# A change to a kernel

A Trainium2 kernel in raw Bass. Each change is traced through the code before it is run; then its result is given, and at the end why.

## The inputs

From the reference program:

~~~python
kernel_name = 'mk_seq_preln_d1_jaxref_r8_549cf1'
_drawn_inputs = setup_inputs
def setup_inputs(seed: int=0):
    np.random.seed(seed)
    _w = jnp.asarray
    def _L0_attn_setup():
        import jax, jax.numpy as jnp
        import numpy as np
        EPS = 1e-05
        HEADS = 16
        DIM_HEAD = 64
        SCALE = DIM_HEAD ** (-0.5)
        def _layernorm(x, g, b):
            mu = jnp.mean(x, axis=-1, keepdims=True)
            var = jnp.var(x, axis=-1, keepdims=True)
            return (x - mu) * jax.lax.rsqrt(var + EPS) * g + b
        key = jax.random.key(seed)
        ks = jax.random.split(key, 4)
        b, n, dim = (2, 256, 128)
        inner = HEADS * DIM_HEAD
        x = jax.random.normal(ks[0], (b, n, dim), dtype=jnp.float32)
        Wq = jax.random.normal(ks[1], (dim, inner), dtype=jnp.float32) * dim ** (-0.5)
        Wkv = jax.random.normal(ks[2], (dim, 2 * DIM_HEAD), dtype=jnp.float32) * dim ** (-0.5)
        Wo = jax.random.normal(ks[3], (inner, dim), dtype=jnp.float32) * inner ** (-0.5)
        return {'x': x, 'ln1_g': jnp.ones((dim,), jnp.float32), 'ln1_b': jnp.zeros((dim,), jnp.float32), 'Wq': Wq, 'Wkv': Wkv, 'Wo': Wo, 'ln2_g': jnp.ones((dim,), jnp.float32), 'ln2_b': jnp.zeros((dim,), jnp.float32)}
    _L0_attn_in = _L0_attn_setup()
    def _L0_ffn_setup():
        import jax, jax.numpy as jnp
        import numpy as np
        H = 128
        F = 512
        E = 8
        TOP_K = 2
        B, S = (1, 256)
        key = jax.random.key(seed)
        k0, k1, k2, k3 = jax.random.split(key, 4)
        hidden_states = jax.random.normal(k0, (B, S, H), dtype=jnp.float32)
        gate_w = jax.random.normal(k1, (E, H), dtype=jnp.float32) * 0.02
        gate_up_w = jax.random.normal(k2, (E, 2 * F, H), dtype=jnp.float32) * 0.02
        down_w = jax.random.normal(k3, (E, H, F), dtype=jnp.float32) * 0.02
        return {'hidden_states': hidden_states, 'gate_w': gate_w, 'gate_up_w': gate_up_w, 'down_w': down_w}
    _L0_ffn_in = _L0_ffn_setup()
    _d = {'L0_attn_x': _L0_attn_in['x'], 'L0_attn_ln1_g': _L0_attn_in['ln1_g'], 'L0_attn_ln1_b': _L0_attn_in['ln1_b'], 'L0_attn_Wq': _L0_attn_in['Wq'], 'L0_attn_Wkv': _L0_attn_in['Wkv'], 'L0_attn_Wo': _L0_attn_in['Wo'], 'L0_attn_ln2_g': _L0_attn_in['ln2_g'], 'L0_attn_ln2_b': _L0_attn_in['ln2_b'], 'L0_ffn_gate_w': _L0_ffn_in['gate_w'], 'L0_ffn_gate_up_w': _L0_ffn_in['gate_up_w'], 'L0_ffn_down_w': _L0_ffn_in['down_w']}
    _x0 = _d['L0_attn_x']
    _d['L0_attn_x'] = jax.random.normal(jax.random.fold_in(jax.random.key(seed), 1), (4, 512, 128), dtype=_x0.dtype)
    del _x0
    return _d
def setup_inputs(seed=0):
    import zlib
    import numpy as np
    out = dict(_drawn_inputs(seed))
    spreads = {'L0_attn_ln1_g': (1.0, 0.2),
     'L0_attn_ln1_b': (0.0, 0.1),
     'L0_attn_ln2_g': (1.0, 0.2),
     'L0_attn_ln2_b': (0.0, 0.1)}
    factors = {'L0_ffn_gate_w': 8.0, 'L0_ffn_gate_up_w': 8.0, 'L0_ffn_down_w': 8.0}
    for name, (base, spread) in spreads.items():
        noise = np.random.default_rng([zlib.crc32(name.encode()), seed]).standard_normal(out[name].shape)
        drawn = base * np.exp(spread * noise) if base else spread * noise
        out[name] = jnp.asarray(drawn.astype(out[name].dtype))
    for name, factor in factors.items():
        out[name] = (out[name] * factor).astype(out[name].dtype)
    return out
~~~

## The kernel

This version passes the check below. Parts that the changes do not touch are left out, as marked.

~~~python
from contextlib import ExitStack
import concourse.bass as bass
from concourse import mybir
F32 = mybir.dt.float32
F32R = mybir.dt.float32r
U32 = mybir.dt.uint32
ALU = mybir.AluOpType
ACT = mybir.ActivationFunctionType
AX_X = mybir.AxisListType.X
P = 128
HEADS = 16
DH = 64
EPS = 1e-5
UH = 8
UP = UH // 2
JT = 4
# ... lines 17 to 19 left out
RAW_SLOTS = 5
def attention_schedule(units):
    slots, lead = UH * JT, MAX_LEAD
    placed = []
    def place(slot, order, kind, u, a):
        placed.append((slot, order, (kind, u, a)))
    for n, kind in enumerate(IN_STEPS):
        place(FIRST_V_AT if kind in ("V", "VC") else -1000 + n, 4, kind, 0, 0)
        for b in range(1, units // 2):
            place(2 * slots * (b - 1) + IN_AT[n] + (LATER if b == 1 else 0), 4, kind, b, 0)
    for n, kind in enumerate(AFTER_STEPS):
        for b in range(units // 2 - 1):
            at = AFTER_AT if b < units // 2 - 2 else LATE_AFTER_AT
            place(2 * slots * (b + 1) + at[n], 4, kind, b, 0)
    for pair in range(units * UP):
        u, p = divmod(pair, UP)
        at = (-30, -13, *FIRST_Q_AT)[pair] if pair < 4 else 8 * pair - 19 - lead
# ... lines 37 to 42 left out
    for n in range(units * slots):
        u, a = divmod(n, slots)
        place(n, 0, "EXP", u, a)
        place(n - 15 if n < 12 else (n - 12) // 2 if n < 32 else n - 16 - lead, 1, "MAX", u, a)
    for n, (head, _) in enumerate(shifts(units)):
        place(FIRST_SHIFT_AT[n] if n < 2 else JT * head - lead + 1, 3, "SHIFT", n, 0)
    for u in range(units):
        after = slots * (u + 1)
        if u < units - 1:
            place(after + SUM_AT[0], 5, "SUM", u, 0)
            place(after + SUM_AT[1], 5, "SUM", u, 1)
            place(after + RECIP_AT[4], 5, "RSPLIT", u, 0)
# ... lines 55 to 62 stand in the diff
                place(start, 6, "SUM", u, half)
                for c in range(4):
                    place(start + 1 + c, 6, "RECIP", u, 4 * half + c)
                place(start + 5, 6, "RSPLIT", u, half)
# ... lines 67 to 74 stand in the diff
MAX_LEAD = 6
IN_STEPS = ("STAT0", "APPLY0", "XT", "XL", "K", "KL", "V", "VC")
IN_AT = (5, 14, 18, 18, 21, 22, 25, 26)
AFTER_AT = (29, 30, 33, 43, 51, 52, 54, 54, 55, 57, 58, 60, 61, 63)
LATE_AFTER_AT = (29, 30, 33, 41, 44, 46, 47, 48, 49, 50, 52, 54, 55, 57)
PV_AT = (6, 8, 9, 11)
NORM_AT = (14, 17, 19, 22)
# ... lines 82 to 85 left out
FIRST_Q_AT = (-3, 3)
# ... lines 87 to 93 left out
SLOT = P * JT
ROW = P + 2
# ... lines 96 to 98 left out
def kernel_body(nc, x, ln1_g, ln1_b, wq, wkv, wo, ln2_g, ln2_b, gate_wT, gate_upT, downT,
                              eye, head_rows, sum_rows, low_parts, lower, out):
    NB, S, D = x.shape
    T = NB * S
    TPB = S // P
    E = gate_wT.shape[1]
    F = gate_upT.shape[2] // 2
    FC = F // P
    UNITS = NB * HEADS // UH
    PAIRS = HEADS // 2
    SCALE = float(DH) ** -0.5
# ... lines 110 to 123 stand in the diff
    last_unit = UNITS - 1
    with ExitStack() as whole:
        def sb(stack, name, shape, dt=F32):
            return stack.enter_context(nc.sbuf_tensor(name, shape, dt))
        def ps(stack, name, shape):
            return stack.enter_context(nc.psum_tensor(name, shape, F32))
        def sem(name):
            return whole.enter_context(nc.semaphore(name))
        ident = sb(whole, "ident", [P, P])
# ... lines 133 to 144 left out
        before = sb(whole, "before", [P, P])
# ... lines 146 to 154 left out
        over = sb(whole, "over", [P, TPB])
# ... lines 156 to 170 left out
        tile_e = sb(whole, "tile_e", [P, MORE])
        tile_j = sb(whole, "tile_j", [P, MORE])
        tile_at = sb(whole, "tile_at", [P, 2, MORE], U32)
# ... lines 174 to 216 left out
        def link(dve, ins):
            ins.then_inc(dve_own, 1)
            count["dve"] += 1
            dve.wait_ge(dve_own, count["dve"])
# ... lines 221 to 224 left out
        def ln_moments(dve, tile):
            for t in range(TPB):
                last = nc.vector.bn_stats(stats[:, t, :], tile[:, t, :])
            link(dve, last)
            for t in range(TPB):
                last = nc.vector.bn_aggr(moments[:, t, :], stats[:, t, :])
            last.then_inc(ln_stats, 1)
        def ln_rsqrt(pool, twice=False):
            scale, add = (1.0 + EPS, EPS * EPS) if twice else (1.0, EPS)
# ... lines 234 to 237 left out
        def ln_apply(dve, dst, src):
            count["ln"] += 1
            dve.wait_ge(ln_rstd, count["ln"])
            for t in range(TPB):
                last = nc.vector.tensor_scalar(dst[:, t, :], src[:, t, :], moments[:, t, 0:1], rstd[:, t:t + 1],
# ... lines 243 to 247 left out
        def after_tensor(pe, kind, b, bank):
            if kind == "YT":
                pe.wait_ge(y_ready, b + 1)
                for t in range(TPB):
                    last = nc.tensor.transpose(bank[:, t * P:(t + 1) * P], yT[:, t * P:(t + 1) * P], ident[:, :])
                last.then_inc(y_turned, 1)
            if kind == "X3T":
                pe.wait_ge(x3_ready, b + 1)
                for t in range(TPB):
                    last = nc.tensor.transpose(bank[:, t * P:(t + 1) * P], xr[:, 0, t, 0:P], ident[:, :])
                last.then_inc(x3_turned, 1)
            if kind == "LOGIT":
# ... lines 260 to 262 left out
                for t in range(TPB):
                    last = nc.tensor.matmul(bank[:, t * E:(t + 1) * E], x3T[:, t * P:(t + 1) * P], gw[:, :],
                                            start=True, stop=True)
                last.then_inc(logit_mm, 1)
            if kind == "RANK":
# ... lines 268 to 272 left out
                last = nc.tensor.matmul(bank[:, 0:TPB * E], ones[:, :],
                                        upto[:, 0:TPB, :].rearrange("p t e -> p (t e)"), start=False, stop=True)
                if b == LB:
                    last = nc.tensor.matmul(bank[:, TPB * E:(TPB + 1) * E], ones[:, :], upto[:, TPB, :], start=True,
                                            stop=True)
                last.then_inc(rank_mm, 1)
        def after_scalar(act, kind, b, bank):
            if kind == "YT":
                act.wait_ge(y_turned, b + 1)
                nc.scalar.activation(z[:, :, :], bank[:, :].rearrange("p (t d) -> p t d", d=P),
                                     ACT.Copy).then_inc(z_ready, 1)
            if kind == "X3T":
                act.wait_ge(x3_turned, b + 1)
                nc.scalar.activation(x3T[:, :], bank[:, :], ACT.Copy).then_inc(x3T_ready, 1)
                act.wait_ge(x3_ready, b + 1)
                nc.scalar.activation(xr[:, 1, :, 0:P], xr[:, 0, :, 0:P], ACT.Copy).then_inc(x3_copied, 1)
# ... lines 289 to 291 left out
        def after_gpsimd(pool, kind, b):
            if kind in ("YSTAT", "XSTAT"):
                ln_rsqrt(pool)
            if kind == "YADD":
# ... lines 296 to 303 left out
                nc.gpsimd.tensor_tensor(tiles, tiles, z[:, :, :], ALU.add).then_inc(y_added, 1)
            if kind == "PLACE":
                if b == 0:
                    pool.wait_ge(rows_filled, 16 * FILLS)
# ... lines 308 to 318 left out
        def after_vector(dve, kind, b, bank):
# ... lines 320 to 334 left out
            if kind == "CHOOSE0":
# ... lines 336 to 338 left out
                nc.vector.tensor_tensor(pr[:, :, :], logits, most[:, :].unsqueeze(2).broadcast_to([P, TPB, E]),
                                        ALU.subtract).then_inc(logit_less, 1)
# ... lines 341 to 356 left out
            if kind == "CHOOSE4":
# ... lines 358 to 360 left out
                for n in range(TOP_K):
                    last = nc.vector.tensor_scalar(pick[:, n, :, :], cnt[:, :, :], float(n), None, ALU.is_equal)
# ... lines 363 to 367 left out
                for t in range(TPB):
                    last = nc.vector.tensor_tensor(upto[:, t + 1, :], upto[:, t, :], picked[:, t, :], ALU.add)
                    if t < TPB - 1:
                        link(dve, last)
                last.then_inc(picked_ready, 1)
# ... lines 373 to 399 left out
        def more_tiles(dve):
            link(dve, nc.vector.tensor_reduce(more[:, :], steps_more[:, :, :], AX_X, ALU.add))
            other = more[:, :].unsqueeze(1).broadcast_to([P, E, E])
            link(dve, nc.vector.tensor_tensor(cmp[:, 0, :, :], other, tri[:, :, :], ALU.mult))
            link(dve, nc.vector.tensor_reduce(more_upto[:, :], cmp[:, 0, :, :], AX_X, ALU.add))
            link(dve, nc.vector.tensor_tensor(more_upto[:, :], more_upto[:, :], more[:, :], ALU.add))
            link(dve, nc.vector.tensor_tensor(passed[:, :, :], more_upto[:, :].unsqueeze(1).broadcast_to([P, MORE, E]),
                                              places[:, 0, :].unsqueeze(2).broadcast_to([P, MORE, E]), ALU.is_le))
            link(dve, nc.vector.tensor_reduce(tile_e[:, :], passed[:, :, :], AX_X, ALU.add))
            link(dve, nc.vector.tensor_tensor(passed[:, :, :], passed[:, :, :],
                                              more[:, :].unsqueeze(1).broadcast_to([P, MORE, E]), ALU.mult))
            link(dve, nc.vector.tensor_reduce(tile_j[:, :], passed[:, :, :], AX_X, ALU.add))
# ... lines 412 to 420 stand in the diff
            n = q % 4
            sp.dma_start(wgu_raw[n][:, :], gate_up_rows[gate_up_at, :]).then_inc(gu_in[n], 16)
            sp.dma_start(wdn_raw[n][:, :, :],
                         down_rows[down_at, :].rearrange("(c p) n -> p c n", p=P)).then_inc(dn_in[n], 16)
        def load_first(sp, e):
            load_expert(sp, e, slice(e * P, (e + 1) * P), slice(e * F, (e + 1) * F))
        def split_gate_up(pool, q):
# ... lines 428 to 432 left out
            nc.gpsimd.tensor_tensor(wgul[m][:, :], wgu_raw[n][:, :], wguh[m][:, :].bitcast(F32),
                                    ALU.subtract).then_inc(w_split, 1)
        def split_down(pool, q):
# ... lines 436 to 439 left out
            nc.gpsimd.tensor_tensor(wdnl[m][:, :, :], wdn_raw[n][:, :, :], wdnh[m][:, :, :].bitcast(F32),
                                    ALU.subtract).then_inc(w_split, 1)
        with ExitStack() as att:
            q_hl = sb(att, "q_hl", [P, Q_SLOTS, S], F32R)
            q_hm = sb(att, "q_hm", [P, Q_SLOTS, S], F32R)
            gcol = sb(att, "gcol", [P, 1])
            bcol = sb(att, "bcol", [P, 1])
            xn = x3
            xnT = z[:, :, :].rearrange("p t d -> p (t d)")
            khh = sb(att, "khh", [P, 2, S], F32R)
            kly = sb(att, "kly", [P, 2, S], F32R)
            v = sb(att, "v", [P, 2, TPB, DH])
            wkh = sb(att, "wkh", [P, P], F32R)
# ... lines 453 to 460 stand in the diff
            fold = sb(att, "fold", [P, 2, S])
            psums = sb(att, "psums", [P, SUM_SLOTS, S])
            sumsel = sb(att, "sumsel", [P, 3, 32])
            headsel = sb(att, "headsel", [P, UP, P], F32R)
            rih = sb(att, "rih", [P, S], F32R)
# ... lines 466 to 478 stand in the diff
            q_ps = ps(att, "q_ps", [P, S])
            max_ps = ps(att, "max_ps", [P, 2, S])
            s_ps = ps(att, "s_ps", [P, 2, S])
            pv_ps = ps(att, "pv_ps", [P, S])
# ... lines 483 to 497 stand in the diff
                return head // UH == last_unit and head % UH in VECTOR_HEADS
            gpsimd_heads = [h for h in range(UNITS * UH) if not vector_sums(h)]
            vector_heads = [h for h in range(UNITS * UH) if vector_sums(h)]
            vec_sum = sem("vec_sum")
            def sums_done(eng, heads):
                eng.wait_ge(head_sum, sum(h < heads for h in gpsimd_heads))
                if any(h < heads for h in vector_heads):
                    eng.wait_ge(vec_sum, sum(h < heads for h in vector_heads))
            def recips(u, pair):
                return u + 1 + (u == last_unit and pair >= 2)
# ... lines 508 to 511 left out
            def _(sp):
                sp.dma_start(x1[:, 0:TPB, :], x_t[0]).then_inc(x1_in[0], 16)
                for dst, src in ((ident[:, :], eye), (gcol[:, :], ln1_g.rearrange("(p o) -> p o", o=1)),
                                 (bcol[:, :], ln1_b.rearrange("(p o) -> p o", o=1)),
                                 (hs_raw, head_rows), (sumsel[:, :, :], sum_rows), (low_rows[:, :], low_parts)):
                    sp.dma_start(dst, src).then_inc(consts_in, 16)
                sp.dma_start(wk_raw[:, 0:DH], wkv[:, 0:DH]).then_inc(wkv_in, 16)
# ... lines 519 to 525 stand in the diff
                                 (gw[:, :], gate_wT), (tri[:, :, :], lower)):
                    sp.dma_start(dst, src).then_inc(consts2_in, 16)
                for kind, u, a in steps:
                    if kind == "SHIFT":
                        head, heads = shift_heads[u]
                        sp.wait_ge(mrow_ready, u + 1)
                        if head >= Q_SLOTS:
                            sp.wait_ge(score_mm, (head + heads - Q_SLOTS) * JT)
# ... lines 534 to 536 left out
                        if u == 0:
                            sp.wait_ge(blank_set, 1)
# ... lines 539 to 545 left out
            def _(pool):
                nc.gpsimd.memset(minus_half[:, :], -0.5).then_inc(half_set, 1)
                pool.wait_ge(half_set, 1)
                def split(raw_ap, high, low, done):
                    link_pool(pool, nc.gpsimd.tensor_scalar(high, raw_ap, 1.0, 1.0, ALU.mult, ALU.mult))
                    nc.gpsimd.tensor_tensor(low, raw_ap, high.bitcast(F32), ALU.subtract).then_inc(done, 1)
                def set_constants(pool):
                    link_pool(pool, nc.gpsimd.memset(blank[:, :, :], 0.0))
                    nc.gpsimd.memset(blank[:, :, P + 1].bitcast(U32), NOWHERE).then_inc(blank_set, 1)
# ... lines 555 to 565 left out
                for kind, u, a in steps:
                    if kind == "STAT0":
                        ln_rsqrt(pool, twice=True)
                    if kind == "STAT0" and u == 0:
                        pool.wait_ge(wkv_in, 48)
                        split(wk_raw, wkh[:, :], wkl[:, :], wkv_split)
                        split(wv_raw, wvh[:, :], wvl[:, :], wkv_split)
                        pool.wait_ge(wq_in, 16)
                        for c in range(2):
                            half = slice(c * S, (c + 1) * S)
                            split(wq_raw[:, half], wqh[:, half], wql[:, half], wq_split)
                    if kind == "Q":
                        k = u * UP + a
                        pool.wait_ge(q_hi, 2 * (k + 1))
                        slots = slice(2 * k % Q_SLOTS, 2 * k % Q_SLOTS + 2)
                        nc.gpsimd.tensor_scalar(q_hm[0:DH, slots, :], q_hl[0:DH, slots, :].bitcast(F32),
                                                1.0, 1.0, ALU.mult, ALU.mult).then_inc(q_top, 1)
                        if k == 0:
# ... lines 584 to 591 stand in the diff
                        if not vector_sums(head):
                            done = gpsimd_heads.index(head)
                            pool.wait_ge(exp_done, (head + 1) * JT)
                            if done >= 1:
                                pool.wait_ge(head_sum, done)
                            nc.gpsimd.tensor_tensor(fold[:, :, :], prob[:, head % 4, 0:2, :],
                                                    prob[:, head % 4, 2:4, :], ALU.add).then_inc(prob_folded, 1)
                            pool.wait_ge(prob_folded, done + 1)
                            if head >= SUM_SLOTS:
                                pool.wait_ge(sum_mm, (head - SUM_SLOTS) // 4 + 1)
                            nc.gpsimd.tensor_tensor(psums[:, head % SUM_SLOTS, :], fold[:, 0, :], fold[:, 1, :],
                                                    ALU.add).then_inc(head_sum, 1)
                    if kind == "XL" and u >= 1:
                        pool.wait_ge(xh_ready, u + 1)
                        nc.gpsimd.tensor_tensor(xl[:, u % 2, :], xnT[:, :], xh[:, u % 2, :].bitcast(F32),
                                                ALU.subtract).then_inc(xl_ready, 1)
                    if kind in AFTER_STEPS:
                        after_gpsimd(pool, kind, u)
                    if kind == "WSPLIT":
                        pool.wait_ge(q_mm, UNITS * UP)
# ... lines 612 to 614 left out
            def _(dve):
                nc.vector.memset(kly[DH:DH + 1, :, :].bitcast(F32), 1.0).then_inc(ones_set, 1)
                for kind, u, a in steps:
# ... lines 618 to 625 left out
                    if kind == "XT":
# ... lines 627 to 632 left out
                        nc.vector.tensor_scalar(xnT[:, :], q_ps[:, :], gcol[:, :], bcol[:, :], ALU.mult,
                                                ALU.add).then_inc(xnT_sb, 1)
                    if kind == "XL" and b == 0:
                        dve.wait_ge(xh_ready, 1)
                        nc.vector.tensor_tensor(xl[:, 0, :], xnT[:, :], xh[:, 0, :].bitcast(F32),
                                                ALU.subtract).then_inc(xl_ready, 1)
                    if kind == "KL":
                        dve.wait_ge(kh_ready, b + 1)
                        nc.vector.tensor_tensor(kly[0:DH, b % 2, :], k_bank(b)[0:DH, :],
                                                khh[0:DH, b % 2, :].bitcast(F32),
                                                ALU.subtract).then_inc(kl_ready, 1)
                    if kind == "QLO":
                        for hd in range(2):
                            h = 2 * (u * UP + a) + hd
                            dve.wait_ge(q_hi, h + 1)
                            nc.vector.tensor_tensor(q_hl[DH:P, h % Q_SLOTS, :], q_ps[DH * hd:DH * hd + DH, :],
                                                    q_hl[0:DH, h % Q_SLOTS, :].bitcast(F32),
                                                    ALU.subtract).then_inc(q_lo, 1)
# ... lines 651 to 659 left out
                    if kind == "EXP" and a % JT == JT - 1 and vector_sums(u * UH + a // JT):
                        head = u * UH + a // JT
                        dve.wait_ge(exp_done, (head + 1) * JT)
                        dve.wait_ge(sum_mm, (head - SUM_SLOTS) // 4 + 1)
                        nc.vector.tensor_reduce(psums[:, head % SUM_SLOTS, :],
                                                prob[:, head % 4, :, :].rearrange("p j s -> p s j"), AX_X,
                                                ALU.add).then_inc(vec_sum, 1)
                    if kind == "RECIP":
                        half, n = divmod(a, 4)
# ... lines 669 to 676 stand in the diff
                    if kind == "RSPLIT":
                        if u >= 1:
                            dve.wait_ge(norm_mm, u * UP + 2 * a)
                        link(dve, nc.vector.tensor_copy(rih[:, :], rinv[:, :]))
                        nc.vector.scalar_tensor_tensor(out=rhl[:, :], in0=rih[:, :].bitcast(F32),
                                                       scalar=low_rows[:, 0:1], in1=rinv[:, :], op0=ALU.mult,
                                                       op1=ALU.add).then_inc(recip_done, 1)
                    if kind == "NORM":
# ... lines 685 to 700 stand in the diff
            def _(act):
                for kind, u, a in steps:
                    b = u
                    if kind == "XT":
                        act.wait_ge(xnT_sb, b + 1)
                        if b >= 2:
                            act.wait_ge(q_mm, (b - 1) * PAIRS)
                        nc.scalar.activation(xh[:, b % 2, :], xnT[:, :], ACT.Copy).then_inc(xh_ready, 1)
                    if kind == "K":
                        act.wait_ge(k_mm, b + 1)
                        nc.scalar.activation(khh[:, b % 2, :], k_bank(b)[:, :], ACT.Copy).then_inc(kh_ready, 1)
                    if kind == "VC":
                        act.wait_ge(v_mm, b + 1)
                        nc.scalar.activation(v[:, b % 2, :, :], q_ps[:, 0:TPB * DH].rearrange("p (t d) -> p t d", d=DH),
                                             ACT.Copy).then_inc(v_ready, 1)
# ... lines 716 to 722 left out
                    if kind == "QHI":
# ... lines 724 to 727 left out
                        for hd in range(2):
                            nc.scalar.activation(q_hl[0:DH, (2 * k + hd) % Q_SLOTS, :], q_ps[DH * hd:DH * hd + DH, :],
                                                 ACT.Copy).then_inc(q_hi, 1)
                    if kind == "EXP":
                        k = u * UH * JT + a
                        head, jt = divmod(k, JT)
                        act.wait_ge(score_mm, k + 1)
                        if k == 0:
# ... lines 736 to 742 stand in the diff
                                act.wait_ge(vec_sum, vector_heads.index(head - 4) + 1)
                            else:
                                act.wait_ge(prob_folded, gpsimd_heads.index(head - 4) + 1)
                        nc.scalar.activation(prob[:, head % 4, jt, :], s_ps[:, k % 2, :], ACT.Exp,
                                             scale=SCALE).then_inc(exp_done, 1)
                    if kind == "RAW":
                        k = u * UP + a
                        act.wait_ge(pv_mm, k + 1)
# ... lines 751 to 762 stand in the diff
                        if b >= 1:
                            act.wait_ge(y_turned, b)
                        nc.scalar.activation(yT[:, :], y_ps[:, :], ACT.Copy).then_inc(y_ready, 1)
                    if kind in AFTER_STEPS:
                        after_scalar(act, kind, b, q_ps)
            @block.tensor
            def _(pe):
                def product(dst, wh, wl, mh, ml, start, stop):
                    nc.tensor.matmul(dst, wh, mh, start=start, stop=False, skip_group_check=True)
                    nc.tensor.matmul(dst, wl, mh, start=False, stop=False, skip_group_check=True)
                    return nc.tensor.matmul(dst, wh, ml, start=False, stop=stop, skip_group_check=True)
# ... lines 774 to 780 left out
                for kind, u, a in steps:
# ... lines 782 to 786 left out
                    if kind == "XT":
                        pe.wait_ge(xn_ready, u + 1)
                        for t in range(TPB):
                            last = nc.tensor.transpose(q_ps[:, t * P:(t + 1) * P], xn[:, t, :], ident[:, :])
                        last.then_inc(x_turned, 1)
                    if kind == "K":
                        pe.wait_ge(xl_ready, u + 1)
                        if u == 0:
                            pe.wait_ge(wkv_split, 2)
                        product(k_bank(u)[:, :], wkh[:, :], wkl[:, :], xh[:, u % 2, :], xl[:, u % 2, :],
                                True, True).then_inc(k_mm, 1)
                    if kind == "V":
                        for t in range(TPB):
                            tile = slice(t * P, (t + 1) * P)
                            last = product(q_ps[:, t * DH:(t + 1) * DH], xh[:, u % 2, tile], xl[:, u % 2, tile],
                                           wvh[:, :], wvl[:, :], t == 0, t == TPB - 1)
                        last.then_inc(v_mm, 1)
                    if kind == "Q":
                        c = (u * UP + a) % PAIRS
                        if u == 0 and a == 0:
                            pe.wait_ge(wq_split, 2)
# ... lines 808 to 820 left out
                    if kind == "SHIFT":
# ... lines 822 to 824 left out
                        for t in range(TPB):
                            last = nc.tensor.transpose(q_ps[0:heads, t * P:(t + 1) * P],
                                                       rowmax[:, group % 2, t, i:i + heads],
                                                       ident[:, :])
                        last.then_inc(shift_mm, 1)
                    if kind == "EXP":
                        k = u * UH * JT + a
                        i, jt = divmod(a, JT)
                        if k == 0:
                            pe.wait_ge(ones_set, 1)
# ... lines 835 to 839 left out
                        if a % (2 * JT) == 0:
                            pe.wait_ge(q_top, u * UP + i // 2 + 1)
# ... lines 842 to 850 left out
                    if kind == "PV":
                        pair, jt = divmod(a, JT)
# ... lines 853 to 856 left out
                        if jt == 0 and k >= 1:
                            pe.wait_ge(raw_ready, k)
                        for hd in range(2):
                            head = 2 * k + hd
                            last = nc.tensor.matmul(pv_ps[DH * hd:DH * hd + DH, :], v[:, b % 2, jt, :],
                                                    prob[:, head % 4, jt, :], start=(jt == 0),
                                                    stop=(jt == JT - 1))
                        if jt == JT - 1:
                            last.then_inc(pv_mm, 1)
                    if kind == "SUM":
                        k = 2 * u + a
                        sums_done(pe, 4 * (k + 1))
                        if a == 0 and u >= 1:
                            pe.wait_ge(ao_ready, u * UP)
                        if a == 1 and u == last_unit:
                            pe.wait_ge(ao_ready, u * UP + 2)
                        for i in range(4):
                            last = nc.tensor.matmul(sum_ps[32 * i:32 * i + 32, :],
# ... lines 875 to 878 left out
                        last.then_inc(sum_mm, 1)
                    if kind == "NORM":
                        k = u * UP + a
                        pe.wait_ge(recip_done, recips(u, a))
                        if k >= 1:
                            pe.wait_ge(ao_ready, k)
                        nc.tensor.matmul(sum_ps[:, :], headsel[:, a, :], rhl[:, :], start=True,
                                         stop=True).then_inc(norm_mm, 1)
# ... lines 887 to 897 stand in the diff
            for m in range(1, E):
                for kept, name, shape in ((wguh, "wguh", [P, 2 * F]), (wgul, "wgul", [P, 2 * F]),
                                          (wdnh, "wdnh", [P, FC, P]), (wdnl, "wdnl", [P, FC, P])):
                    kept.append(sb(moe, f"{name}{m}", shape, F32R))
# ... lines 902 to 908 stand in the diff
            ha = sb(moe, "ha", [P, 3, S])
            hh = sb(moe, "hh", [P, 4, S], F32R)
            hl = sb(moe, "hl", [P, 4, S], F32R)
            eo = sb(moe, "eo", [P, 2, S])
            eow = sb(moe, "eow", [P, 2, TPB, P])
            part_in = [[wguh[1 + b][:, n * S:(n + 1) * S].bitcast(F32).rearrange("p (t d) -> p t d", d=P)
                        for n in range(TOP_K)] for b in range(NB)]
            gate_ps = ps(moe, "gate_ps", [P, 2, S])
            up_ps = ps(moe, "up_ps", [P, 2, S])
            down_ps = ps(moe, "down_ps", [P, 2, S])
            bank = ps(moe, "xt_ps", [P, S])
            turn_ps = ps(moe, "turn_ps", [P, S])
            names = """xt_mm xeh_ready xel_ready gate_mm up_mm gelu_done ha_ready hh_ready hl_ready
# ... lines 922 to 928 stand in the diff
            DOWN_LAG = 3
            def sent(eng, k):
                eng.wait_ge(parts_sent[k % 2], 16 * TPB * (k // 2 + 1))
            def down_done(eng, n):
                eng.wait_ge(down_mm, n + 1)
            block2 = moe.enter_context(nc.Block())
# ... lines 935 to 944 stand in the diff
                    if q >= 4:
# ... lines 946 to 967 stand in the diff
                for b in range(NB):
                    for n in range(TOP_K):
                        sp.dma_start(part_in[b][n], parts[n * T + b * S:n * T + (b + 1) * S, :].rearrange(
                            "(p t) d -> p t d", t=TPB)).then_inc(parts_in[b], 16)
                for b in range(NB):
                    sp.wait_ge(out_ready, b + 1)
                    sp.dma_start(out_t[b], x1[:, b * TPB:(b + 1) * TPB, :]).then_inc(out_sent, 16)
                sp.wait_ge(out_sent, 16 * NB)
            @block2.gpsimd
            def _(pool):
                def send(k):
                    pool.wait_ge(eow_ready, k + 1)
# ... lines 980 to 986 stand in the diff
                    after_gpsimd(pool, kind, LB)
                    if kind == "YSTAT":
                        split_gate_up(pool, 1)
                    if kind == "XSTAT":
# ... lines 991 to 1002 left out
            def _(dve):
                def x_low(k):
                    dve.wait_ge(xeh_ready, k + 1)
                    nc.vector.tensor_tensor(xel[:, k % 2, :], bank[:, :], xeh[:, k % 2, :].bitcast(F32),
                                            ALU.subtract).then_inc(xel_ready, 1)
                def low_part(n):
                    dve.wait_ge(hh_ready, n + 1)
                    nc.vector.tensor_tensor(hl[:, n % 4, :], ha[:, n % 3, :], hh[:, n % 4, :].bitcast(F32),
                                            ALU.subtract).then_inc(hl_ready, 1)
# ... lines 1012 to 1015 left out
                    nc.vector.tensor_copy(eo[:, k % 2, :], down_ps[:, k % 2, :]).then_inc(eo_ready, 1)
                def weigh(k):
                    dve.wait_ge(turn_mm, k + 1)
# ... lines 1019 to 1025 stand in the diff
                x_low(0)
                for n in range(NS):
                    k, fc = divmod(n, FC)
                    dve.wait_ge(gelu_done, n + 1)
# ... lines 1030 to 1032 left out
                    nc.vector.tensor_tensor(ha[:, n % 3, :], up_ps[:, n % 2, :], gl[:, n % 2, :],
                                            ALU.mult).then_inc(ha_ready, 1)
# ... lines 1035 to 1046 left out
                for b in range(NB):
# ... lines 1048 to 1050 left out
                    nc.vector.tensor_tensor(tiles, tiles, part_in[b][1], ALU.add).then_inc(out_ready, 1)
            @block2.scalar
            def _(act):
                def x_high(k):
# ... lines 1055 to 1057 left out
                    nc.scalar.activation(xeh[:, k % 2, :], bank[:, :], ACT.Copy).then_inc(xeh_ready, 1)
                def high_part(n):
# ... lines 1060 to 1062 left out
                    nc.scalar.activation(hh[:, n % 4, :], ha[:, n % 3, :], ACT.Copy).then_inc(hh_ready, 1)
# ... lines 1064 to 1066 left out
                for n in range(NS):
# ... lines 1068 to 1074 left out
                    if fc == 1 and k + 1 < NT:
                        x_high(k + 1)
                high_part(NS - 1)
            @block2.tensor
            def _(pe):
                def product(dst, wh, wl, mh, ml, start, stop):
                    nc.tensor.matmul(dst, wh, mh, start=start, stop=False)
# ... lines 1082 to 1092 stand in the diff
                    if k >= 1:
                        pe.wait_ge(eow_ready, k)
                    for r in range(TPB):
                        last = nc.tensor.transpose(turn_ps[:, r * P:(r + 1) * P], eo[:, k % 2, r * P:(r + 1) * P],
                                                   ident[:, :])
                    last.then_inc(turn_mm, 1)
# ... lines 1099 to 1183 left out
~~~

## The check

Each version is built for the chip and then run in the instruction-level simulator with its race detector on. The run must end, and the outputs must be finite and agree with the reference within bounds. A version can fail by a data race, a semaphore race, a deadlock, NaN or inf, wrong values, a read of memory that it has not written, or a refusal by the build. The simulator fills memory that was never written with NaN and refuses most reads of bytes that still belong to an earlier tile. The race detector takes semaphore waits and drains, with what follows from them, as order. Queue order serves between TensorE's matmuls and transposes, except in the row-tile case below; on another engine it does not order a compute instruction's write after an earlier compute instruction's read, whatever the distance. It also counts as data races, when nothing orders them, two engines on one PSUM bank and 32-partition quadrant, reads included; two matmuls from different row tiles of one tiling mode into one bank and quadrant; and two Pool instructions in which different Q7 cores both read or both write the same 16 partitions, the cores being counted from each operand's start partition. A wait on an engine's compute instruction covers its earlier compute instructions. Most reads of SBUF or PSUM bytes last written under another tensor's name are refused, padding included.

## Change 1, to the kernel above

~~~diff
--- before.py
+++ after.py
@@ -55,8 +55,6 @@
             for c in range(UP):
                 place(after + RECIP_AT[c], 5, "RECIP", u, c)
                 place(after + NORM_AT[c], 5, "NORM", u, c)
-                place(after + NORM_AT[c] + 1, 5, "HIGH", u, c)
-                place(after + NORM_AT[c] + 2, 5, "LOW", u, c)
                 place(after + NORM_AT[c] + OUT_LAG, 5, "OUT", u, c)
         else:
             for half, start in enumerate((after + HALF_AT[0], after + HALF_AT[1])):
@@ -67,8 +65,6 @@
                 for c in range(2):
                     pair = 2 * half + c
                     place(start + 6 + c, 8, "NORM", u, pair)
-                    place(start + 7 + c, 6, "HIGH", u, pair)
-                    place(start + 7 + c, 7, "LOW", u, pair)
                     place(max(start + 8 + c, after + HALF_AT[1]), 9, "OUT", u, pair)
     place(slots * units - 16, 9, "WSPLIT", 0, 0)
     return [step for _, _, step in sorted(placed, key=lambda entry: entry[:2])]
@@ -110,14 +106,14 @@
     assert D == P and S == 4 * P and JT == TPB and UNITS == 2 * NB
     x_t = x.rearrange("b (t p) d -> b p t d", p=P)
     out_t = out.rearrange("b (t p) d -> b p t d", p=P)
-    sorted_rows = nc.dram_tensor("sorted_rows", [E * T, ROW], F32).ap()
+    sorted_rows = nc.dram_tensor("sorted_rows", [(E + 1) * T, ROW], F32).ap()
     parts = nc.dram_tensor("parts", [TOP_K * T, P], F32).ap()
     gate_up_rows = gate_upT.rearrange("e p n -> (e p) n")
     down_rows = downT.rearrange("e f n -> (e f) n")
     MORE = (TOP_K * T - TOP_K) // SLOT
     NT = E + MORE
     LB = NB - 1
-    FILLS = E * T // SLOT
+    FILLS = (E + 1) * T // SLOT
     steps = attention_schedule(UNITS)
     shift_heads = shifts(UNITS)
     first_heads = [head for head, _ in shift_heads]
@@ -412,9 +408,9 @@
             link(dve, nc.vector.tensor_tensor(tile_j[:, :], places[:, 1, :], tile_j[:, :], ALU.subtract))
             link(dve, nc.vector.tensor_scalar(tile_j[:, :], tile_j[:, :], float(T // SLOT - 1), float(SLOT), ALU.min,
                                               ALU.mult))
-            link(dve, nc.vector.tensor_scalar(tile_e[:, :], tile_e[:, :], float(E - 1), float(T), ALU.min, ALU.mult))
-            link(dve, nc.vector.tensor_tensor(tile_j[:, :], tile_j[:, :], tile_e[:, :], ALU.add))
-            link(dve, nc.vector.tensor_scalar(tile_e[:, :], tile_e[:, :], 1.0 / T, float(P), ALU.mult, ALU.mult))
+            link(dve, nc.vector.scalar_tensor_tensor(out=tile_j[:, :], in0=tile_e[:, :], scalar=float(T),
+                                                     in1=tile_j[:, :], op0=ALU.mult, op1=ALU.add))
+            link(dve, nc.vector.tensor_scalar(tile_e[:, :], tile_e[:, :], float(E - 1), float(P), ALU.min, ALU.mult))
             nc.vector.tensor_copy(tile_at[:, 0, :], tile_e[:, :])
             nc.vector.tensor_copy(tile_at[:, 1, :], tile_j[:, :]).then_inc(tiles_ready, 1)
         def load_expert(sp, q, gate_up_at, down_at):
@@ -453,8 +449,7 @@
             wkl = sb(att, "wkl", [P, P], F32R)
             wvh = sb(att, "wvh", [P, DH], F32R)
             wvl = sb(att, "wvl", [P, DH], F32R)
-            woh = sb(att, "woh", [P, PAIRS, P], F32R)
-            wol = sb(att, "wol", [P, PAIRS, P], F32R)
+            wof = sb(att, "wof", [P, PAIRS, P])
             rowmax = sb(att, "rowmax", [P, 2, TPB, 4])
             mrow = sb(att, "mrow", [4, 2, S], F32R)
             prob = sb(att, "prob", [P, 4, JT, S])
@@ -466,13 +461,10 @@
             rhl = sb(att, "rhl", [P, S], F32R)
             low_rows = sb(att, "low_rows", [P, 1])
             raw = sb(att, "raw", [P, RAW_SLOTS, S])
-            ao = sb(att, "ao", [P, S])
-            rinv = ao
-            aoh = sb(att, "aoh", [P, 2, S], F32R)
-            aol = sb(att, "aol", [P, 2, S], F32R)
+            ao = sb(att, "ao", [P, 2, S])
+            rinv = sb(att, "rinv", [P, S])
             blank = sb(att, "blank", [P, TPB, ROW])
             wq_raw = prob[:, 0, 0:2, :].rearrange("p a s -> p (a s)")
-            wo_raw = prob[:, 0, 2:4, :].rearrange("p a (c n) -> p (a c) n", n=P)
             wk_raw = prob[:, 1, 0, 0:P]
             wv_raw = prob[:, 1, 0, P:P + DH]
             hs_raw = prob[:, 1, 1, :].rearrange("p (u n) -> p u n", n=P)
@@ -483,15 +475,15 @@
             sum_ps = ps(att, "sum_ps", [P, S])
             y_ps = ps(att, "y_ps", [P, S])
             blank_set = sem("blank_set")
-            names = """wkv_in wq_in wo_in ones_set wkv_split wq_split wo_split headsel_set
+            names = """wkv_in wq_in wo_in ones_set wkv_split wq_split headsel_set
                 xn_ready x_turned xnT_sb xh_ready xl_ready k_mm kh_ready kl_ready v_mm v_ready
                 q_mm q_hi q_lo q_top max_mm max_done shift_mm mrow_ready score_mm exp_done
-                pv_mm raw_ready prob_folded head_sum sum_mm recip_done norm_mm ao_ready aoh_ready ao_split
+                pv_mm raw_ready prob_folded head_sum sum_mm recip_done norm_mm ao_ready
                 out_mm""".split()
-            (wkv_in, wq_in, wo_in, ones_set, wkv_split, wq_split, wo_split, headsel_set,
+            (wkv_in, wq_in, wo_in, ones_set, wkv_split, wq_split, headsel_set,
              xn_ready, x_turned, xnT_sb, xh_ready, xl_ready, k_mm, kh_ready, kl_ready, v_mm, v_ready,
              q_mm, q_hi, q_lo, q_top, max_mm, max_done, shift_mm, mrow_ready, score_mm, exp_done,
-             pv_mm, raw_ready, prob_folded, head_sum, sum_mm, recip_done, norm_mm, ao_ready, aoh_ready, ao_split,
+             pv_mm, raw_ready, prob_folded, head_sum, sum_mm, recip_done, norm_mm, ao_ready,
              out_mm) = [sem(n) for n in names]
             mrow_in = [sem(f"mrow_in{n}") for n in range(2)]
             def vector_sums(head):
@@ -519,7 +511,7 @@
                 sp.dma_start(wk_raw[:, DH:P], wkv[:, 0:DH]).then_inc(wkv_in, 16)
                 sp.dma_start(wv_raw, wkv[:, DH:2 * DH]).then_inc(wkv_in, 16)
                 sp.dma_start(wq_raw, wq).then_inc(wq_in, 16)
-                sp.dma_start(wo_raw, wo.rearrange("(c p) n -> p c n", p=P)).then_inc(wo_in, 16)
+                sp.dma_start(wof[:, :, :], wo.rearrange("(c p) n -> p c n", p=P)).then_inc(wo_in, 16)
                 for b in range(1, NB):
                     sp.dma_start(x1[:, b * TPB:(b + 1) * TPB, :], x_t[b]).then_inc(x1_in[b], 16)
                 for dst, src in ((g2[:, :], ln2_g.partition_broadcast(P)), (b2[:, :], ln2_b.partition_broadcast(P)),
@@ -584,8 +576,6 @@
                             pool.wait_ge(consts_in, 96)
                             nc.gpsimd.tensor_scalar(headsel[:, :, :], hs_raw, 1.0, 1.0, ALU.mult,
                                                     ALU.mult).then_inc(headsel_set, 1)
-                            pool.wait_ge(wo_in, 16)
-                            split(wo_raw, woh[:, :, :], wol[:, :, :], wo_split)
                             set_constants(pool)
                     if kind == "EXP" and a % JT == JT - 1:
                         head = u * UH + a // JT
@@ -669,8 +659,6 @@
                         quarter = slice(n * P, (n + 1) * P)
                         if n == 0:
                             dve.wait_ge(sum_mm, 2 * u + half + 1 if u == last_unit else 2 * (u + 1))
-                            if u >= 1:
-                                dve.wait_ge(ao_split, u * UP + 2 * half)
                         last = nc.vector.reciprocal(rinv[:, quarter], sum_ps[:, quarter])
                         if n == 3:
                             link(dve, last)
@@ -685,16 +673,10 @@
                         k = u * UP + a
                         dve.wait_ge(norm_mm, k + 1)
                         dve.wait_ge(raw_ready, k + 1)
-                        if a >= 1:
-                            dve.wait_ge(ao_split, k)
-                        dve.wait_ge(recip_done, recips(u, a))
-                        nc.vector.tensor_tensor(ao[:, :], sum_ps[:, :], raw[:, k % RAW_SLOTS, :],
+                        if k >= 2:
+                            dve.wait_ge(out_mm, k - 1)
+                        nc.vector.tensor_tensor(ao[:, k % 2, :], sum_ps[:, :], raw[:, k % RAW_SLOTS, :],
                                                 ALU.mult).then_inc(ao_ready, 1)
-                    if kind == "LOW":
-                        k = u * UP + a
-                        dve.wait_ge(aoh_ready, k + 1)
-                        nc.vector.tensor_tensor(aol[:, k % 2, :], ao[:, :], aoh[:, k % 2, :].bitcast(F32),
-                                                ALU.subtract).then_inc(ao_split, 1)
                     if kind in AFTER_STEPS:
                         after_vector(dve, kind, b, q_ps)
             @block.scalar
@@ -736,7 +718,6 @@
                             act.wait_ge(wkv_split, 2)
                             act.wait_ge(wq_split, 2)
                             act.wait_ge(headsel_set, 1)
-                            act.wait_ge(wo_split, 1)
                         elif head >= 4 and jt == 0:
                             act.wait_ge(pv_mm, (head - 4) // 2 + 1)
                             if vector_sums(head - 4):
@@ -751,12 +732,6 @@
                         if k >= RAW_SLOTS:
                             act.wait_ge(ao_ready, k - RAW_SLOTS + 1)
                         nc.scalar.activation(raw[:, k % RAW_SLOTS, :], pv_ps[:, :], ACT.Copy).then_inc(raw_ready, 1)
-                    if kind == "HIGH":
-                        k = u * UP + a
-                        act.wait_ge(ao_ready, k + 1)
-                        if k >= 2:
-                            act.wait_ge(out_mm, k - 1)
-                        nc.scalar.activation(aoh[:, k % 2, :], ao[:, :], ACT.Copy).then_inc(aoh_ready, 1)
                     if kind == "OUT" and (u * UP + a) % PAIRS == PAIRS - 1:
                         b = (u * UP + a) // PAIRS
                         act.wait_ge(out_mm, PAIRS * (b + 1))
@@ -887,11 +862,13 @@
                     if kind == "OUT":
                         k = u * UP + a
                         c = k % PAIRS
-                        pe.wait_ge(ao_split, k + 1)
+                        pe.wait_ge(ao_ready, k + 1)
+                        if k == 0:
+                            pe.wait_ge(wo_in, 16)
                         if c == 0 and b >= 1:
                             pe.wait_ge(y_ready, b)
-                        product(y_ps[:, :], woh[:, c, :], wol[:, c, :], aoh[:, k % 2, :], aol[:, k % 2, :],
-                                c == 0, c == PAIRS - 1).then_inc(out_mm, 1)
+                        nc.tensor.matmul(y_ps[:, :], wof[:, c, :], ao[:, k % 2, :], start=c == 0,
+                                         stop=c == PAIRS - 1).then_inc(out_mm, 1)
                     if kind in AFTER_STEPS:
                         after_tensor(pe, kind, u, q_ps)
         with ExitStack() as moe:
@@ -902,7 +879,8 @@
             for n in range(2, 4):
                 wgu_raw.append(sb(moe, f"wgu_raw{n}", [P, 2 * F]))
                 wdn_raw.append(sb(moe, f"wdn_raw{n}", [P, FC, P]))
-            xs = sb(moe, "xs", [P, 3, TPB, ROW])
+            XS = 7
+            xs = sb(moe, "xs", [P, XS, TPB, ROW])
             xeh = sb(moe, "xeh", [P, 2, S], F32R)
             xel = sb(moe, "xel", [P, 2, S], F32R)
             gl = sb(moe, "gl", [P, 2, S])
@@ -922,7 +900,7 @@
                 eo_ready turn_mm eow_ready out_ready out_sent""".split()
             (xt_mm, xeh_ready, xel_ready, gate_mm, up_mm, gelu_done, ha_ready, hh_ready, hl_ready,
              eo_ready, turn_mm, eow_ready, out_ready, out_sent) = [sem(n) for n in names]
-            xs_in = [sem(f"xs_in{n}") for n in range(3)]
+            xs_in = [sem(f"xs_in{n}") for n in range(XS)]
             parts_sent = [sem(f"parts_sent{n}") for n in range(2)]
             parts_in = [sem(f"parts_in{b}") for b in range(NB)]
             NS = NT * FC
@@ -935,10 +913,10 @@
             @block2.sync
             def _(sp):
                 def load_rows(k, at):
-                    if k >= 3:
-                        sent(sp, k - 3)
-                    sp.dma_start(xs[:, k % 3, :, :],
-                                 sorted_rows[at, :].rearrange("(p r) c -> p r c", r=TPB)).then_inc(xs_in[k % 3], 16)
+                    if k >= XS:
+                        sent(sp, k - XS)
+                    sp.dma_start(xs[:, k % XS, :, :],
+                                 sorted_rows[at, :].rearrange("(p r) c -> p r c", r=TPB)).then_inc(xs_in[k % XS], 16)
                 def weights_free(q):
                     sp.wait_ge(w_split, 2 * (q - 3))
                 for q in range(2, 6):
@@ -946,22 +924,22 @@
                         weights_free(q)
                     load_first(sp, q)
                 sp.wait_ge(rows_sent, 16 * TOP_K * TPB * NB)
-                for k in range(3):
+                for k in range(XS):
                     load_rows(k, slice(k * T, k * T + SLOT))
                 for q in range(6, E):
                     weights_free(q)
                     load_first(sp, q)
                 sp.wait_ge(tiles_ready, 1)
-                for k in range(3, NT):
-                    m = k - 3
+                for k in range(XS, NT + 1):
+                    m = k - XS
                     if m < MORE:
                         weights_free(E + m)
                         at = sp.value_load(tile_at[0:1, 0, m:m + 1], min_val=0, max_val=(E - 1) * P)
                         load_expert(sp, E + m, bass.ds(at, P), bass.ds(at * FC, F))
                     if k < E:
                         load_rows(k, slice(k * T, k * T + SLOT))
-                    else:
-                        at = sp.value_load(tile_at[0:1, 1, k - E:k - E + 1], min_val=0, max_val=E * T - SLOT)
+                    elif k < NT:
+                        at = sp.value_load(tile_at[0:1, 1, k - E:k - E + 1], min_val=0, max_val=(E + 1) * T - SLOT)
                         load_rows(k, bass.ds(at, SLOT))
                 sent(sp, NT - 2)
                 sent(sp, NT - 1)
@@ -980,7 +958,7 @@
                     for r in range(TPB):
                         nc.gpsimd.indirect_dma_start(
                             out=parts, out_offset=bass.IndirectOffsetOnAxis(
-                                ap=xs[:, k % 3, r, P + 1:P + 2].bitcast(U32), axis=0),
+                                ap=xs[:, k % XS, r, P + 1:P + 2].bitcast(U32), axis=0),
                             in_=eow[:, k % 2, r, :], in_offset=None, bounds_check=TOP_K * T - 1,
                             oob_is_err=False).then_inc(parts_sent[k % 2], 16)
                 for kind in AFTER_STEPS:
@@ -1019,7 +997,7 @@
                     if k >= 2:
                         sent(dve, k - 2)
                     nc.vector.tensor_tensor(eow[:, k % 2, :, :], turn_ps[:, :].rearrange("p (t d) -> p t d", d=P),
-                                            xs[:, k % 3, :, P:P + 1].broadcast_to([P, TPB, P]),
+                                            xs[:, k % XS, :, P:P + 1].broadcast_to([P, TPB, P]),
                                             ALU.mult).then_inc(eow_ready, 1)
                 for kind in AFTER_STEPS:
                     after_vector(dve, kind, LB, bank)
@@ -1082,11 +1060,11 @@
                     nc.tensor.matmul(dst, wl, mh, start=False, stop=False)
                     return nc.tensor.matmul(dst, wh, ml, start=False, stop=stop)
                 def turn_in(k):
-                    pe.wait_ge(xs_in[k % 3], 16 * (k // 3 + 1))
+                    pe.wait_ge(xs_in[k % XS], 16 * (k // XS + 1))
                     if k >= 1:
                         pe.wait_ge(xel_ready, k)
                     for r in range(TPB):
-                        last = nc.tensor.transpose(bank[:, r * P:(r + 1) * P], xs[:, k % 3, r, 0:P], ident[:, :])
+                        last = nc.tensor.transpose(bank[:, r * P:(r + 1) * P], xs[:, k % XS, r, 0:P], ident[:, :])
                     last.then_inc(xt_mm, 1)
                 def turn_out(k):
                     pe.wait_ge(eo_ready, k + 1)
~~~

### Trace

1. Hunks in order.
- Schedule: HIGH and LOW steps leave both unit branches.
- `sorted_rows` grows to `(E + 1) * T` rows; `FILLS` follows.
- `more_tiles`: the clamp of `tile_e` moves after the row address; one `scalar_tensor_tensor` is new.
- `woh`/`wol` become fp32 `wof`; `wo_raw` in `prob` goes.
- `ao` gets two fp32 slots, `rinv` its own tensor; `aoh`, `aol` go.
- Semaphores `wo_split`, `aoh_ready`, `ao_split` go.
- The Wo DMA lands in `wof`; the Pool split and ACT's `wo_split` wait go.
- RECIP loses its `ao_split` wait; NORM loses `ao_split` and `recip_done` and gains `out_mm`; LOW and HIGH bodies go.
- OUT is one fp32 matmul behind `ao_ready` and `wo_in`.
- MoE: `xs` has 7 slots with 7 `xs_in` semaphores; SP loops and all users index `% XS`.

2. Sizes: T = 2048, SLOT = 512, E = 8, so `FILLS` = 9*2048/512 = 36 and the fill wait is 576. The fill loop is left out, so its use of `FILLS` is not visible; the blank source and the `rows_filled` wait are. PLACE for b == 0 waits `16 * FILLS` before any scatter, and SP waits `rows_sent` before any row load. Thus blank rows 16384 to 18431 are covered by the same chain as the padding rows.

3. `more_tiles`, unused tile: `tile_e` = 8 when place m is at or beyond the total. `tile_j` = min(`places[:, 1, :]` - total, 3) * 512, at most 1536. Could it go negative? With all eight passed, the place is not below the total, so no. The address is 8*2048 + 1536 = 17920 at most, equal to `(E + 1) * T - SLOT` = 17920, and the window ends at row 18432, the tensor's end. The expert row is min(8, 7)*128 = 896, equal to `(E - 1) * P`. For a used tile, e <= 7, the old sum results. All numbers are integers below 2^24, exact in fp32.

4. The new `scalar_tensor_tensor` reads `tile_e` and `tile_j` from SBUF, both starting at partition 0, immediate scalar, output over in1 element for element. It and its neighbours on DVE are all inside `link`, so the read of `tile_e` is complete before the next instruction overwrites it, and that one is linked before `tensor_copy`. Closed.

5. An unused tile now reads blank rows: zeros, weight 0, index NOWHERE. The send has `bounds_check=TOP_K * T - 1, oob_is_err=False`, so those rows are dropped. Zero activations stay finite.

6. `wof` is [128, 8, 128] fp32, written whole by the single DMA on `wo_in` (16). First reader: OUT with k == 0 waits `wo_in` 16. PE is in order, so later OUTs are behind it. Nothing else writes it. In `prob` the remaining raw views are wq, wk, wv, hs; ACT's first EXP still waits `wkv_split`, `wq_split`, `headsel_set`, which follow those reads. The wo view is gone, so its missing wait guards nothing.

7. OUT operands: stationary `wof[:, c, :]` K = 128, M = 128, moving `ao[:, k % 2, :]` N = 512, both fp32, output one bank. PV already multiplies fp32 by fp32 at N = 512. `skip_group_check` is gone; does another group open in `y_ps` between c = 0 and c = 7? Banks are q 1, max 2, s 2, pv, sum, y: 8 in all. Printed writers of `y_ps` are only OUT. `k_bank` is left out, but every K product starts and stops in one call, and its readers for b = 0 (ACT high, then DVE KL) precede the DVE NORM that feeds OUT. The accumulation flags c == 0 start, c == 7 stop are right.

8. `ao` slots: NORM k writes slot k % 2 after `out_mm` >= k - 1, i.e. OUT k-2 has completed. k = 2 waits 1 (OUT 0), k = 17 waits 16 (OUT 15), k = 31 waits 30 (OUT 29). OUT k waits `ao_ready` k + 1. The write over the earlier DVE write is covered by the same chain.

9. `rinv`: DVE queue order does not order a write after a read. RSPLIT's `scalar_tensor_tensor` reads `rinv`; the next RECIP writes it with no `ao_split` wait. Is there another chain? RECIP of unit u waits `sum_mm`; SUM a = 0 waits `ao_ready` >= 4u; that increment comes from DVE NORM 4u-1, later in DVE's queue than the RSPLIT of u-1 and behind `norm_mm`, which PE issues after `recip_done`. So the read is covered. Last unit, half 1: `sum_mm` 16 comes from SUM a = 1, which waits `ao_ready` 30, after NORM 29 and so after RSPLIT half 0. Closed.

10. The dropped `recip_done` wait in NORM guarded `ao` against `rinv` when they were one buffer; now they are apart. `sum_ps` is still protected: PE NORM waits `recip_done` before overwriting what RECIP read, and DVE NORM waits `norm_mm`. `rih` and `rhl` in RSPLIT are behind `norm_mm` for u >= 1 (28 and 30 for the last unit).

11. Deadlock from the new wait? PE NORM k+1 waits `ao_ready` k+1, hence OUT k-2 must stand before it on PE. Within a unit, k = 2: OUT 0 at 14 + `OUT_LAG`, PE NORM 3 at 22. `OUT_LAG` is left out. LOW stood at +2, so a small lag of 2 or more is natural. Formerly ACT's HIGH 2 at slot 20 waited on OUT 0 too, with ACT's following EXPs feeding PE's score banks, so a lag much over 7 would already have stuck. DVE now waits at 19 rather than ACT at 20: a lag up to 5 closes at once. Across units OUT k-2 is earlier. Last unit: NORM 2 is at h1+6, OUT 0 and 1 at max(h0+8, h1) and max(h0+9, h1), ahead of PE NORM 3 at h1+7 since h0 is 9 slots before h1. Only an unusual lag leaves doubt.

12. MoE rows: NT = 15. The first loop loads k = 0..6, all below E. The second runs k = 7..15: m = 0..8, expert loads for m = 0..6 (8..14). k = 7 loads fixed rows; k = 8..14 use `tile_at` columns 0..6; k = 15 loads nothing. Slot reuse: load 7 waits `sent(0)`, load 14 waits `sent(7)`. Before, expert 8+m was followed by a load behind `sent(m)`; that is unchanged, so SP never blocks earlier and rows are further ahead.

13. `sent(k)` follows the send, which follows `eow_ready`, the weigh read and the PE transposes, and means the DMAs that use the index column ended. So slot overwrite is ordered. `xs_in[k % 7]`: turn_in(7) waits 32, and the second increment is issued only after `sent(0)`, so the waits cannot be met by the wrong load.

14. Space: attention loses 18432 and gains 10240 bytes per partition. MoE gains 4*2080 = 8320. Printed MoE tensors: weights 86016, raws 12288, `xs` 14560, the rest 43008, total 155872. Outer scope by visible views: first weight set and two raws 28672, `x1` 8192, `x3`, `z`, `yT`, `x3T` 8192, `xr` 4160, constants about 7 KiB, giving roughly 212000 against about 208 KiB by the Trainium skill's SBUF page. Outer lines are left out, so the total cannot be formed.

15. Weighing: no ordering loss found. The riskiest new access is RECIP's write of `rinv` after RSPLIT's read, closed by `pe.wait_ge(ao_ready, u * UP)` and its last-unit twin. Residual doubts are `OUT_LAG` and SBUF space. The forecast is a pass.

Verdict before the run: it passes the check (chance of passing: 85 in 100).

### Result

The version passed the check. It also gave the right result on a Trainium2 chip.

## Why change 1 passed

A near version failed with a data race:

~~~text
RaceCondition: Single-core race (core 0)
WRITE(parts) without proper synchronization with prior op WRITE(parts) that updates parts_sent0 to 336, but this WRITE only waited on parts_sent0 >= 320. Both are SDMA packets (numbered per (queue, engine) ring, over the whole run, in the order their producers registered them): prior is packet #72 on SWDGE queue 0 (qPoolDynamic) engine 0; current is packet #76 on SWDGE queue 0 (qPoolDynamic) engine 0: same ring (engine 0), but no packet from #72 up to (not including) #76 carries DMB or WB, and a bit on the later packet itself orders nothing before it. Remedy: DMB or WB on the earlier packet (o [cut]
[cut]
~~~

From that version to this one:

~~~diff
--- before.py
+++ after.py
@@ -107,5 +107,5 @@
     x_t = x.rearrange("b (t p) d -> b p t d", p=P)
     out_t = out.rearrange("b (t p) d -> b p t d", p=P)
-    sorted_rows = nc.dram_tensor("sorted_rows", [E * T, ROW], F32).ap()
+    sorted_rows = nc.dram_tensor("sorted_rows", [(E + 1) * T, ROW], F32).ap()
     parts = nc.dram_tensor("parts", [TOP_K * T, P], F32).ap()
     gate_up_rows = gate_upT.rearrange("e p n -> (e p) n")
@@ -114,5 +114,5 @@
     NT = E + MORE
     LB = NB - 1
-    FILLS = E * T // SLOT
+    FILLS = (E + 1) * T // SLOT
     steps = attention_schedule(UNITS)
     shift_heads = shifts(UNITS)
@@ -409,7 +409,7 @@
             link(dve, nc.vector.tensor_scalar(tile_j[:, :], tile_j[:, :], float(T // SLOT - 1), float(SLOT), ALU.min,
                                               ALU.mult))
-            link(dve, nc.vector.tensor_scalar(tile_e[:, :], tile_e[:, :], float(E - 1), float(T), ALU.min, ALU.mult))
-            link(dve, nc.vector.tensor_tensor(tile_j[:, :], tile_j[:, :], tile_e[:, :], ALU.add))
-            link(dve, nc.vector.tensor_scalar(tile_e[:, :], tile_e[:, :], 1.0 / T, float(P), ALU.mult, ALU.mult))
+            link(dve, nc.vector.scalar_tensor_tensor(out=tile_j[:, :], in0=tile_e[:, :], scalar=float(T),
+                                                     in1=tile_j[:, :], op0=ALU.mult, op1=ALU.add))
+            link(dve, nc.vector.tensor_scalar(tile_e[:, :], tile_e[:, :], float(E - 1), float(P), ALU.min, ALU.mult))
             nc.vector.tensor_copy(tile_at[:, 0, :], tile_e[:, :])
             nc.vector.tensor_copy(tile_at[:, 1, :], tile_j[:, :]).then_inc(tiles_ready, 1)
@@ -940,5 +940,5 @@
                         load_rows(k, slice(k * T, k * T + SLOT))
                     elif k < NT:
-                        at = sp.value_load(tile_at[0:1, 1, k - E:k - E + 1], min_val=0, max_val=E * T - SLOT)
+                        at = sp.value_load(tile_at[0:1, 1, k - E:k - E + 1], min_val=0, max_val=(E + 1) * T - SLOT)
                         load_rows(k, bass.ds(at, SLOT))
                 sent(sp, NT - 2)
~~~

The easiest place to break was the scatter of an unused spare tile. `weigh` makes tile k wait for `sent(dve, k - 2)`, so neighbouring tiles' scatters into `parts` stay in flight together and must name different rows.

The near version clamped `tile_e` to 7 before forming the row address. An unused tile therefore fell inside expert 7's region, which can hold rows that another tile also sends. The message fits this: `parts_sent0` gains 64 per even tile, so 320 is five even tiles (0 to 8) and 336 is tile 10's first scatter. The later write waited only for 320. It is likely tile 11, a spare tile on the same rows as tile 10. The message does not name the tiles, and the values of `places` are left out. The starting kernel had the same clamp and passed. With three `xs` slots its load of tile k + 2 waited for `sent(sp, k - 1)`, which likely kept neighbouring scatters apart through the TensorE order. With seven slots that wait reaches much further back. The TensorE loop is left out, so this part is inferred.

Here `in0=tile_e[:, :], scalar=float(T)` runs before the clamp. With `tile_e` = 8 the address is 16896 to 17920, all in blank rows, whose index `NOWHERE` is dropped by `bounds_check=TOP_K * T - 1, oob_is_err=False`. The extra rows are filled by 36 `FILLS`, and the load limit rises to match.

The deciding rule comes from the message and the Trainium skill's DMA page: two DMAs on one ring that write the same rows are not ordered without a wait that covers the first one's completion.

The trace in hindsight. The forecast was right. Steps 3 and 5 decided the changed lines: unused tiles get addresses from 16896 to 17920, and their rows are dropped. They checked range and finiteness, but never asked whether an unused tile could scatter the same `parts` rows as its in-flight neighbour, which is what the near version failed on.

Step 15's "no ordering loss found" does not hold for the scatters. The near version shares every other changed line and raced, while the starting kernel with the same clamp did not, so the rest of the change had removed an order between neighbouring scatters. Steps 12 and 13 followed the seven slots only for slot reuse and blocking, and missed this. The new row address makes that order unnecessary. Step 11 rested on the left-out `OUT_LAG` and `HALF_AT`, step 14 on left-out outer tensors, step 2 on the unseen fill loop. The pass settles the deadlock and space doubts and shows the blank rows filled. The chip run gave the right result too.

To carry over. When surplus loop trips are steered by a clamped index into a scatter pipeline that keeps two tiles in flight, check that a surplus trip cannot name destination rows of a real tile, as well as that its address is in range.
